# A change to a kernel

A Trainium2 kernel in raw Bass. Each change is traced through the code before it is run; then its result is given, and at the end why.

## The inputs

The reference program's inputs, by name, type and shape:

~~~text
x: float32 [8, 256, 128]
cond_8: float32 [8, 8]
L0_cond_W_base: float32 [128, 128]
L0_cond_b_base: float32 [128]
L0_cond_As: float32 [8, 16, 128]
L0_cond_Bs: float32 [8, 128, 16]
L0_ffn_ln1_w: float32 [128]
L0_ffn_ln1_b: float32 [128]
L0_ffn_ln2_w: float32 [128]
L0_ffn_ln2_b: float32 [128]
L0_ffn_smha_sim: float32 [128, 8]
L0_ffn_smha_gates: float32 [8]
L0_ffn_q_proj: float32 [8, 128, 128]
L0_ffn_k_proj: float32 [8, 128, 128]
L0_ffn_v_proj: float32 [8, 128, 128]
L0_ffn_o_proj: float32 [8, 128, 128]
L0_ffn_moe_sim: float32 [128, 8]
L0_ffn_moe_gates: float32 [8]
L0_ffn_w1: float32 [8, 128, 128]
L0_ffn_w2: float32 [8, 128, 128]
L1_cond_W_up: float32 [8, 256, 128]
L1_cond_b_up: float32 [8, 256]
L1_cond_W_gate: float32 [8, 256, 128]
L1_cond_b_gate: float32 [8, 256]
L1_cond_W_down: float32 [8, 128, 256]
L1_cond_b_down: float32 [8, 128]
L1_ffn_wg: float32 [128, 16]
L1_ffn_bg: float32 [16]
L1_ffn_w1: float32 [16, 128, 32]
L1_ffn_b1: float32 [16, 32]
L1_ffn_w2: float32 [16, 32, 128]
L1_ffn_b2: float32 [16, 128]
L1_ffn_gamma: float32 [128]
L1_ffn_beta: float32 [128]
L2_cond_skill_gate: float32 [8, 128, 512]
L2_cond_skill_up: float32 [8, 128, 512]
L2_cond_skill_down: float32 [8, 512, 128]
L2_cond_shared_gate: float32 [128, 512]
L2_cond_shared_up: float32 [128, 512]
L2_cond_shared_down: float32 [512, 128]
L2_ffn_phi_w: float32 [2048, 128]
L2_ffn_phi_b: float32 [2048]
L2_ffn_expert_w: float32 [64, 128, 128]
L2_ffn_expert_b: float32 [64, 128]
L3_cond_weight: float32 [8, 128, 128]
L3_cond_mask: float32 [128, 128]
L3_cond_bias: float32 [128]
L3_ffn_Wq: float32 [128, 128]
L3_ffn_Wk_c: float32 [128, 32]
L3_ffn_Wv_c: float32 [128, 32]
L3_ffn_Wk: float32 [32, 128]
L3_ffn_Wv: float32 [32, 128]
L3_ffn_Wo: float32 [128, 128]
L3_ffn_W_shared_in: float32 [128, 512]
L3_ffn_W_shared_out: float32 [256, 128]
L3_ffn_W1_shared: float32 [128, 512]
L3_ffn_W2_experts: float32 [8, 256, 128]
L3_ffn_Wg_gate: float32 [128, 2]
L3_ffn_We_gate: float32 [128, 8]
L3_ffn_group_bias: float32 [2]
L3_ffn_expert_bias: float32 [8]
L3_ffn_norm1_w: float32 [128]
L3_ffn_norm2_w: float32 [128]
~~~

## The kernel

This version passes the check below. Parts that the changes do not touch are left out, as marked.

~~~python
import numpy as np
import concourse.bass as bass
from concourse import mybir
from contextlib import ExitStack
F32 = mybir.dt.float32
BF16 = mybir.dt.bfloat16
U32 = mybir.dt.uint32
I32 = mybir.dt.int32
ALU = mybir.AluOpType
ACT = mybir.ActivationFunctionType
X = mybir.AxisListType.X
P = 128
T = 256
K = 2
NB = 8
U = 2
NI = NB // U
E = 8
# ... lines 19 to 25 left out
HALF = 1024
# ... lines 27 to 32 stand in the diff
def _constants():
    cols = []
    def put(name, a):
        a = np.asarray(a, np.float32)
        full = np.zeros((P, a.shape[1]), np.float32)
        full[:a.shape[0]] = a
        at = sum(c.shape[1] for c in cols)
        CONSTS[name] = (at, at + a.shape[1], a.shape[0])
        cols.append(full)
# ... lines 42 to 49 left out
    ang = np.arange(T, dtype=np.float32)[:, None] * inv[None]
    d = k % DH
# ... lines 52 to 60 stand in the diff
    put("selG", ((k[:, None] % 32 < 8) & (k[:, None] % 4 == np.arange(4 * P)[None] // P)))
    put("ones3", np.ones((3, P)))
# ... lines 63 to 75 stand in the diff
    GTR1.2 MH1.2 SPR1.2 O1.3 MOE.2 GTR0.4 NT1.3 UG0.2 SPR0.4 LOG1.3 COND.5 UG1.2 MH0.3 DN.2 MH1.3 NT0.5 QK.4
    GTR1.3 L1G.2 LOG0.5 SPR1.3 VT.4 SC.4 MOE.3 PT.4 GTR0.5 UG0.3 AT.4 SPR0.5 COND.6 O1.4 UG1.3 QK.5 DN.3 NT1.4
    SC.5 L1G.3 NT0.6 LOG1.4 VT.5 PT.5 MH0.4 GTR1.4 MH1.4 AT.5 LOG0.6 SPR1.4 O1.5 MOE.4 GTR0.6 NT1.5 UG0.4 SPR0.6
    LOG1.5 COND.7 UG1.4 MH0.5 MH1.5 DN.4 QK.6 L1G.4 GTR1.5 NT0.7 SC.6 SPR1.5 VT.6 PT.6 LOG0.7 MOE.5 AT.6 GTR0.7
# ... lines 80 to 86 stand in the diff
    QKC.4 GTR1.3 LX.2 VC.4 GX0.5 EX.4 PTC.4 GTR0.5 SI0.3 RW0.5 RW1.5 SI1.3 QKC.5 DN.3 AF1.4 AF0.6 EX.5 LX.3
    GX1.4 VC.5 PTC.5 GU0.4 GTR1.4 GU1.4 GX0.6 GTR0.6 AF1.5 SI0.4 RW0.6 RW1.6 SI1.4 GU0.5 GU1.5 GX1.5 DN.4 QKC.6
# ... lines 89 to 95 stand in the diff
    S8B0.3 GB0.4 S8B1.3 S8M0.2 GE0.4 S8M1.2 LN1.3 NH1.3 X1.2 HM0.2 GA1.3 LN0.5 S8A0.4 HM1.2 S8A1.4 NH0.5 GB1.3
    GE1.3 LA.2 L1.2 S8M0.3 GA0.5 S8M1.3 GB0.5 MXA.4 GE0.5 X1.3 S8B0.4 S8B1.4 S8A0.5 HM0.3 S8A1.5 LN0.6 LN1.4
# ... lines 98 to 209 left out
class Signals:
    def __init__(self, sem):
        self.stores_left = sem("stores_left")
# ... lines 213 to 224 stand in the diff
        self.inputs1 = sem("inputs1")
# ... lines 226 to 250 left out
        self.gate_ready = sem("gate_ready")
        self.gate_T = sem("gate_T")
        self.gateT_ready = sem("gateT_ready")
# ... lines 254 to 267 left out
        self.l1_diff = sem("l1_diff")
# ... lines 269 to 275 stand in the diff
        self.phib_ready = sem("phib_ready")
# ... lines 277 to 367 left out
def build(nc, A, out):
    with ExitStack() as ctx:
# ... lines 370 to 373 left out
        PS = [ctx.enter_context(nc.psum_tensor(f"ps{u}", [P, 4, 512], F32)) for u in range(U)]
        PF = [PS[u][:, :, :].rearrange("p b c -> p (b c)") for u in range(U)]
        cst = sb("cst", [P, NF32])
        cbf = sb("cbf", [P, NBF], BF16)
        cpart = sb("cpart", [P, 2])
        condc = sb("condc", [P, NB, E])
        def con(name):
            a, b, rows = CONSTS[name]
# ... lines 382 to 384 left out
        def con_all_rows(name):
            a, b, _ = CONSTS[name]
            return cbf[:, a - NF32:b - NF32]
        ident, identb = con("ident"), sb("identb", [P, P], BF16)
        ones = con("ones")
# ... lines 390 to 396 stand in the diff
                n = int(np.prod(shape[1:]))
# ... lines 398 to 409 left out
        cond = sb("cond", [P, NB, E])
        top = sb("top", [P, NB, 8])
        idx = sb("idx", [P, NB, 8], U32)
        sumb = sb("sumb", [P, NB])
        wsel = sb("wsel", [P, NB, 2])
        x2R, uR = sb("x2R", [P, NB, T]), sb("uR", [P, NB, T])
# ... lines 416 to 428 left out
        yT = per_stream("yT", [P, K, P])
# ... lines 430 to 446 stand in the diff
        def gate_pairs(shape):
# ... lines 448 to 457 stand in the diff
        gss, grn, glow, gtop = (gate_pairs([P, K]) for _ in range(4))
# ... lines 459 to 465 stand in the diff
        attT = [ta([P, 384]) for _ in range(U)]
# ... lines 467 to 570 left out
                step(name, int(b))
# ... lines 572 to 604 stand in the diff
            def step_a(n, b):
                u = b % 2
                if n == "LE":
                    e = sp.value_load(idx[0:1, b, 0:1], min_val=0, max_val=E - 1)
                    if b >= 2:
                        sp.wait_ge(s.y1_ready, at(b - 2))
                    sp.dma_start(wexp[u], A["l1_experts"][e]).then_inc(second[u], 16)
            walk(ORDER_A["SP"], step_a)
            sp.wait_ge(s.a_done, 1)
            sp.dma_start(l1b2, A["l1b2"]).then_inc(s.l1b2_loaded, 16)
# ... lines 615 to 634 left out
            def step_d(n, b):
                u = b % 2
                if n == "ST":
                    sp.wait_ge(s.out_ready, at(b))
                    sp.dma_start(out[b], xC[u][:, :]).then_inc(out_stored[u], 16)
# ... lines 640 to 643 left out
            for u in range(2):
                sp.wait_ge(out_stored[u], 16 * NI)
            sp.sem_inc(s.stores_left, 1)
# ... lines 647 to 664 stand in the diff
                u = b % 2
                if n == "COND":
                    if b == 0:
# ... lines 668 to 677 stand in the diff
                        pe.wait_ge(s.nT_ready, nth("DVE", "NH0 NH1", f"NH{g}.{b}"))
                        for k in range(K):
# ... lines 680 to 685 stand in the diff
                        pe.wait_ge(s.sq_ready, nth("ACT", "AF0 AF1", f"AF{g}.{b}"))
# ... lines 687 to 689 left out
                        last.then_inc(s.logit_mm, 1)
# ... lines 691 to 700 stand in the diff
                            pe.wait_ge(s.gelu_ready, at(b, 2, 1))
                        for h in range(2):
                            for c in range(4):
                                row = slice(32 * c, 32 * c + 32)
                                last = mm(wide[:, c, h * T:(h + 1) * T], selR[row, h, :], gateR[g][row, :], start=True, stop=True)
# ... lines 706 to 712 stand in the diff
                        for e in range(E):
# ... lines 714 to 716 left out
                    last.then_inc(s.qk_mm, 1)
# ... lines 718 to 724 stand in the diff
                        for e in range(E):
# ... lines 726 to 792 left out
                if n == "L1G":
                    pe.wait_ge(s.y1_ready, at(b))
                    for k in range(K):
# ... lines 796 to 802 stand in the diff
                    pe.wait_ge(s.route_ready, 1)
# ... lines 804 to 813 left out
            selM = con("selM").rearrange("k (j p) -> k j p", j=4)
# ... lines 815 to 957 left out
            def step_d(n, b):
                u = b % 2
                if n[:2] == "CL":
# ... lines 961 to 977 left out
# ... lines 978 to 983 stand in the diff
# ... lines 984 to 990 left out
                if n == "S":
                    pe.wait_ge(s.x3_ready, at(b))
                    mm(low[:, 0, T:2 * T], wb3[:, b, :], x2R[:, b, :], start=True, stop=True).then_inc(s.s_mm, 1)
# ... lines 994 to 1138 left out
            walk(ORDER_BD["PE"], step_bd)
# ... lines 1140 to 1158 stand in the diff
                u = b % 2
                for g in range(2):
                    bank = (front, back)[g]
                    if n == f"AF{g}":
                        act.wait_ge(s.nT_T, nth("PE", "NT0 NT1", f"NT{g}.{b}"))
                        if b >= 2:
                            act.wait_ge(s.logit_mm, nth("PE", "LOG0 LOG1", f"LOG{g}.{b - 2}"))
# ... lines 1166 to 1171 left out
                        act.drain().then_inc(s.nC_ready, 1)
                        av(nsq[g][u][:, :], nrm[g][u][:, :], ACT.Square).then_inc(s.sq_ready, 1)
                    if n == f"GX{g}":
                        act.wait_ge(s.gdiff, nth("DVE", "GB0 GB1", f"GB{g}.{b}"))
                        av(gd[g][u], gd[g][u], ACT.Exp).then_inc(s.gexp, 1)
                    if n == f"GTR{g}":
# ... lines 1178 to 1184 stand in the diff
                        if b >= 2:
                            act.wait_ge(s.attn_scaled, at(b - 2, 2, 1))
                        av(rwB[u][:, 4 * h:4 * h + 4, :].rearrange("p e t -> p (e t)"),
                           wide[:, 2 * h:2 * h + 2, :].rearrange("p c t -> p (c t)"), ACT.Copy).then_inc(s.gateB_ready, 1)
                    if n == f"GU{h}":
                        act.wait_ge(s.moe_hid, at(b, 2, h))
                        if b >= 2:
# ... lines 1192 to 1197 stand in the diff
                        act.wait_ge(s.score_mm, at(b - 2))
                    av(qkC[u].rearrange("p a t -> p (a t)"), mid, ACT.Copy).then_inc(s.qk_ready, 1)
                if n == "VC":
# ... lines 1201 to 1203 left out
                    av(vT[u].rearrange("p k d -> p (k d)"), tail[:, 0:T], ACT.Copy).then_inc(s.v_ready, 1)
# ... lines 1205 to 1209 left out
                if n == "PTC":
# ... lines 1211 to 1213 left out
                    av(attT[u], mid[:, 0:3 * P], ACT.Copy).then_inc(s.probT_ready, 1)
# ... lines 1215 to 1223 left out
                if n == "LX":
# ... lines 1225 to 1231 stand in the diff
                    act.wait_ge(s.l1_hid_mm, at(b, 2, h))
# ... lines 1233 to 1283 left out
            def step_d(n, b):
                u = b % 2
                if n[:2] == "CL":
# ... lines 1287 to 1292 left out
                    av(eC[u][:, 2 * a:2 * a + 2, :].rearrange("p a t -> p (a t)"), low[:, a % 2, :],
                       ACT.Exp).then_inc(s.eC_ready, 1)
                if n == "S":
# ... lines 1296 to 1298 left out
                    if b >= 2:
# ... lines 1300 to 1306 stand in the diff
                    if b >= 2:
                        act.wait_ge(s.attn_mm, NB + at(b - 2, 2, 1))
                    av(V3[u].rearrange("p t h d -> p (t h) d")[:, :, 0:DH], low[:, 1, 0:T].rearrange("p (h d) -> p h d", d=DH),
                       ACT.Copy).then_inc(s.v_ready, 1)
                if n == "NM":
                    act.wait_ge(s.nm_T, at(b))
                    av(nmT, scores[:, 0, 0:P].bitcast(BF16), ACT.Copy).then_inc(s.nmT_ready, 1)
# ... lines 1314 to 1356 left out
        def _(dve):
            V = nc.vector
            dr = dve.drain
            def rsqrt(y, v, t):
# ... lines 1361 to 1365 left out
                for _ in range(3):
# ... lines 1367 to 1369 left out
                    V.tensor_tensor(t, t, v, ALU.mult)
# ... lines 1371 to 1431 stand in the diff
                    full = [P, K, E]
                    if n == f"LN{g}":
                        src = bank[:, 0:T].rearrange("p (k d) -> p k d", k=K)
# ... lines 1435 to 1464 left out
                    if n == f"GB{g}":
                        L, D, S, m8, low0, top0 = gl_[g][u], gd[g][u], gs_[g][u], gm_[g][u], glow[g][u], gtop[g][u]
# ... lines 1467 to 1477 left out
                        V.scalar_tensor_tensor(D, L, 0.0, top0.unsqueeze(2).to_broadcast(full), ALU.max,
                                               ALU.subtract).then_inc(s.gdiff, 1)
# ... lines 1480 to 1482 left out
                        V.tensor_tensor(L, L, low0.unsqueeze(2).to_broadcast(full), ALU.is_gt)
# ... lines 1484 to 1490 stand in the diff
                            dve.wait_ge(s.gate_T, nth("PE", "GTR0 GTR1", f"GTR{g}.{b - 2}"))
# ... lines 1492 to 1494 left out
                        dr()
# ... lines 1496 to 1503 stand in the diff
                        dve.wait_ge(s.gateB_ready, at(b, 2, h))
# ... lines 1505 to 1513 left out
                    if n == f"S8M{h}":
                        dve.wait_ge(s.gate_bc, nth("PE", "SPR0 SPR1", f"SPR1.{b}"))
                        V.tensor_tensor(S8m[u][:, half, :], S8m[u][:, half, :],
                                        wide[:, 2 * h:2 * h + 2, :].rearrange("p c (e t) -> p (c e) t", t=T),
# ... lines 1518 to 1523 stand in the diff
                    dr()
                    V.tensor_reduce(mx[u][:, 0:1], att[u][:, 0:P], X, ALU.max, negate=True)
                    V.tensor_reduce(mx[u][:, 1:2], att[u][:, P:3 * P], X, ALU.max, negate=True).then_inc(s.mx_ready, 1)
                if n == "X1":
                    dve.wait_ge(s.moe_mm, at(b))
                    V.tensor_tensor(x2R[:, b, :], tail[:, 0:T], x2R[:, b, :], ALU.add).then_inc(s.x1_ready, 1)
                for j in range(2):
                    if n == f"HM{j}":
                        dve.wait_ge(s.silu_ready, at(b, 2, j))
                        V.scalar_tensor_tensor(h1[u][:, j, :], tail[:, T:2 * T], wexp[u][:, 3 * T + 2 + j:3 * T + 3 + j],
                                               h1[u][:, j, :], ALU.add, ALU.mult).then_inc(s.hid1_ready, 1)
# ... lines 1535 to 1590 left out
            V.tensor_scalar(route, route, float(NB), None, ALU.mult)
# ... lines 1592 to 1598 stand in the diff
                V.match_replace(rR, rm8, rR, -1.0)
# ... lines 1600 to 1606 left out
            def step_b(n, b):
# ... lines 1608 to 1685 left out
                for h in range(2):
# ... lines 1687 to 1703 left out
                    if n == f"JA{h}":
                        dve.wait_ge(s.c_loaded, 16 * len(c_loads))
                        dve.wait_ge(s.yt_mm, h + 1)
                        V.tensor_tensor(ytl[:, 8 * h:8 * h + 8, :],
                                        high[:, 2 * h:2 * h + 2, :].rearrange("p c (t d) -> p (c t) d", d=P),
                                        ebb[:, 8 * h:8 * h + 8, :], ALU.add).then_inc(s.yt_ready, 1)
            low, scores = PS[0], PS[1]
            def step_d(n, b):
                u = b % 2
# ... lines 1713 to 1718 stand in the diff
                    dr()
                    V.tensor_tensor(csF[:, 0:512], csF[:, 0:512], csF[:, 512:1024], ALU.add)
                    dr()
                    V.tensor_tensor(csumS[:, :], csF[:, 0:T], csF[:, T:2 * T], ALU.add).then_inc(s.csum_ready, 1)
# ... lines 1723 to 1837 left out
                if n == "OUT":
# ... lines 1839 to 1841 left out
                    V.tensor_tensor(xC[u][:, :], x3, low[:, 3, 0:T], ALU.add).then_inc(s.out_ready, 1)
# ... lines 1843 to 1845 left out
            walk(ORDER_BD["DVE"], step_bd)
# ... lines 1847 to 1853 stand in the diff
            def step_a(n, b):
                u = b % 2
                for g in range(2):
                    if n == f"RA{g}":
                        pool.wait_ge(s.zn_stats, nth("DVE", "LN0 LN1", f"LN{g}.{b}"))
                        G.tensor_scalar(lnva[g][u], lnmv[g][u][:, :, 1], EPS, None, ALU.add)
                        pool.drain()
                        G.tensor_tensor(lnrs[g][u], lnva[g][u], half_neg, ALU.pow).then_inc(s.zn_rstd, 1)
                    if n == f"RG{g}":
# ... lines 1863 to 1869 stand in the diff
                        if j < 2:
                            G.tensor_tensor(phib, phib, phib_parts[:, j, :], ALU.subtract)
                            pool.drain()
                    pool.dma_start(phib_d.rearrange("j (p q) -> p j q", q=16), phib_parts[:, :, :]).then_inc(s.parts_stored, 16)
                if n == "PX":
                    pool.wait_ge(s.consts_bf, 1)
                    G.tensor_copy(selPx[0:64], con("selP").unsqueeze(1).to_broadcast([64, ST, P]))
                    pool.drain()
                    G.memset(mcR[64:67, :, :], 1.0)
                    pool.drain()
# ... lines 1880 to 1886 left out
            pool.drain().then_inc(s.phib_ready, 1)
# ... lines 1888 to 1890 left out
            def step_b(n, b):
                u = b % 2
                if n == "RSZ":
                    pool.wait_ge(s.zn_stats, 2 * NB + at(b))
                    G.tensor_scalar(varz[u], mv[u][:, :, 1], EPS, None, ALU.add)
                    pool.drain()
                    G.tensor_tensor(rstd[u][:, :], varz[u], half_neg, ALU.pow).then_inc(s.zn_rstd, 1)
                for h in range(2):
                    half = slice(8 * h, 8 * h + 8)
                    if n == f"JR{h}":
                        pool.wait_ge(s.xn_pre, h + 1)
                        G.tensor_scalar(var16[:, half], mv16[:, half, 1], EPS, None, ALU.add)
                        pool.drain()
                        G.tensor_tensor(rstd16[:, half], var16[:, half], neg16, ALU.pow).then_inc(s.yr_ready, 1)
# ... lines 1905 to 1910 stand in the diff
                    w = w3raw[:, b:b + 1, :].to_broadcast(batches)
                    G.tensor_tensor(wb3[:, :, :] if b == 0 else w3y[:, :, :], w, y, ALU.mult)
                if n == "WA" and b > 0:
                    pool.drain()
# ... lines 1915 to 1924 left out
            def step_d(n, b):
                u = b % 2
                if n == "CSA":
# ... lines 1928 to 1930 left out
                    G.tensor_tensor(csA, eC[u][:, 0:4, :].rearrange("p a t -> p (a t)"),
                                    eC[u][:, 4:8, :].rearrange("p a t -> p (a t)"), ALU.add).then_inc(s.cs_pool, 1)
                if n == "CSB":
                    pool.wait_ge(s.eC_ready, at(b, 8, 5))
# ... lines 1935 to 1940 stand in the diff
                    G.tensor_tensor(qm[u], qR.unsqueeze(1).to_broadcast([P, 4, T]),
                                    con("headg").unsqueeze(2).to_broadcast([P, 4, T]), ALU.mult).then_inc(s.qm_ready, 1)
                if n == "RS1":
                    pool.wait_ge(s.ss1_ready, at(b))
                    G.tensor_scalar(msq, ss, 1.0 / P, RMS_EPS, ALU.mult, ALU.add)
                    pool.drain()
# ... lines 1947 to 1958 left out
def kernel(**kw):
# ... lines 1960 to 1963 left out
    rows = lambda a: np.ascontiguousarray(np.broadcast_to(a.reshape(1, -1), (P, a.size)))
    mid = lambda a: np.ascontiguousarray(a.transpose(1, 0, 2))
    l1, l2, l3 = "L1_ffn_", "L2_cond_", "L3_ffn_"
# ... lines 1967 to 1986 left out
    A_np = {
        "x": v["x"].transpose(0, 2, 1),
# ... lines 1989 to 2001 stand in the diff
        "l1b1": v[l1 + "b1"].reshape(4, P).T, "l1b2": own_rows,
# ... lines 2003 to 2018 left out
    A = {n: nc.dram_tensor("in_" + n, a.shape, F32, kind="ExternalInput").ap() for n, a in A_np.items()}
# ... lines 2020 to 2023 left out
~~~

## The check

Each version is built for the chip and then run in the instruction-level simulator with its race detector on. The run must end, and the outputs must be finite and agree with the reference within bounds. A version can fail by a data race, a semaphore race, a deadlock, NaN or inf, wrong values, a read of memory that it has not written, or a refusal by the build. The simulator fills memory that was never written with NaN and refuses most reads of bytes that still belong to an earlier tile.

## Change 1, to the kernel above

~~~diff
--- before.py
+++ after.py
@@ -27,6 +27,7 @@
 NSLOT = 64
 PSLOT = 32
 ST = 16
+HEADW = 4 * P + NB + 4 + 4 * 8 + 2 * 16
 SCALE0 = float(1.0 / np.sqrt(np.float32(P)))
 SCALE3 = float(1.0 / np.sqrt(np.float32(DH)))
 CONSTS = {}
@@ -52,9 +53,9 @@
     put("cos", np.cos(ang)[:, d // 2].T)
     put("sin", np.sin(ang)[:, d // 2].T * np.where(d % 2 == 0, -1, 1)[:, None])
     put("headg", (k[:, None] % 32 // DH == np.arange(4)[None]))
-    put("selR", (k[:, None] % 32 == 2 * (k[:, None] // 32) + np.arange(2 * P)[None] // P))
     put("rowb", (k[:, None] // 16 == np.arange(NB)[None]))
     c4 = np.arange(4 * P)[None]
+    put("selR", (k[:, None] % 32 < 3 * E) & (k[:, None] % E == 2 * (k[:, None] // 32) + np.arange(2 * P)[None] // P))
     put("selM", (k[:, None] % 16 == 4 * (c4 // P) + c4 % P // 32))
     put("selD", (np.arange(64)[:, None] % 32 == np.arange(HALF)[None] // PSLOT))
     put("selP", (np.arange(64)[:, None] % PSLOT == k[None] % PSLOT))
@@ -63,13 +64,13 @@
     put("later", np.tril(np.ones((3, 2)), -1))
     return np.concatenate(cols, 1)
 _CONST_ARRAY = _constants()
-NF32 = CONSTS["selM"][0]
+NF32 = CONSTS["selR"][0]
 NBF = CONSTS["ones3"][1] - NF32
 ORDER_A = {
     "SP": """
     LE.0 LE.1 LE.2 LE.3 LE.4 LE.5 LE.6 LE.7""",
     "PE": """
-    COND.0 NT0.0 LOG0.0 GTR0.0 COND.1 SPR0.0 NT0.1 QK.0 LOG0.1 SC.0 VT.0 PT.0 GTR0.1 AT.0 SPR0.1 COND.2 O1.0
+    COND.0 WM.0 NT0.0 LOG0.0 GTR0.0 COND.1 SPR0.0 NT0.1 QK.0 LOG0.1 SC.0 VT.0 PT.0 GTR0.1 AT.0 SPR0.1 COND.2 O1.0
     QK.1 VT.1 NT1.0 SC.1 NT0.2 LOG1.0 LOG0.2 PT.1 MH0.0 AT.1 MH1.0 GTR1.0 SPR1.0 O1.1 MOE.0 GTR0.2 NT1.1 UG0.0
     COND.3 SPR0.2 LOG1.1 UG1.0 MH0.1 NT0.3 MH1.1 DN.0 QK.2 LOG0.3 GTR1.1 L1G.0 SC.2 SPR1.1 VT.2 PT.2 GTR0.3 AT.2
     MOE.1 SPR0.3 O1.2 UG0.1 QK.3 UG1.1 NT1.2 COND.4 SC.3 DN.1 LOG1.2 L1G.1 MH0.2 NT0.4 VT.3 PT.3 LOG0.4 AT.3
@@ -80,7 +81,7 @@
     UG0.5 SPR0.7 O1.6 UG1.5 QK.7 DN.5 NT1.6 SC.7 L1G.5 LOG1.6 VT.7 PT.7 MH0.6 AT.7 MH1.6 GTR1.6 SPR1.6 O1.7
     MOE.6 NT1.7 UG0.6 LOG1.7 MH0.7 UG1.6 MH1.7 GTR1.7 DN.6 SPR1.7 L1G.6 MOE.7 UG0.7 UG1.7 DN.7 L1G.7""",
     "ACT": """
-    AF0.0 GX0.0 GTR0.0 RW0.0 RW1.0 AF0.1 QKC.0 EX.0 GX0.1 VC.0 PTC.0 GTR0.1 RW0.1 RW1.1 QKC.1 VC.1 AF1.0 AF0.2
+    AF0.0 GX0.0 RX.0 CV.0 GTR0.0 RW0.0 RW1.0 AF0.1 QKC.0 EX.0 GX0.1 VC.0 PTC.0 GTR0.1 RW0.1 RW1.1 QKC.1 VC.1 AF1.0 AF0.2
     EX.1 PTC.1 GX1.0 GU0.0 GU1.0 GTR1.0 GX0.2 GTR0.2 AF1.1 SI0.0 RW0.2 RW1.2 SI1.0 GU0.1 AF0.3 GX1.1 GU1.1 DN.0
     QKC.2 GTR1.1 LX.0 GX0.3 EX.2 VC.2 PTC.2 GTR0.3 RW0.3 RW1.3 SI0.1 QKC.3 SI1.1 AF1.2 DN.1 EX.3 LX.1 AF0.4
     GX1.2 GU0.2 VC.3 PTC.3 GTR1.2 GU1.2 GX0.4 GTR0.4 AF1.3 SI0.2 RW0.4 RW1.4 SI1.2 GU0.3 DN.2 GU1.3 GX1.3 AF0.5
@@ -89,7 +90,7 @@
     GTR1.5 AF0.7 LX.4 EX.6 VC.6 PTC.6 GX0.7 GTR0.7 SI0.5 RW0.7 RW1.7 SI1.5 QKC.7 DN.5 AF1.6 EX.7 LX.5 GX1.6 VC.7
     PTC.7 GU0.6 GU1.6 GTR1.6 AF1.7 SI0.6 GU0.7 GX1.7 SI1.6 GTR1.7 GU1.7 DN.6 LX.6 SI0.7 SI1.7 DN.7 LX.7""",
     "DVE": """
-    LN0.0 NH0.0 GA0.0 GB0.0 GE0.0 LN0.1 S8A0.0 NH0.1 S8A1.0 GA0.1 MXA.0 GB0.1 GE0.1 S8B0.0 S8B1.0 S8A0.1 LN0.2
+    LN0.0 WB.0 NH0.0 WF.0 GA0.0 GB0.0 RCA.0 GE0.0 LN0.1 RCB.0 S8A0.0 NH0.1 S8A1.0 GA0.1 MXA.0 GB0.1 GE0.1 S8B0.0 S8B1.0 S8A0.1 LN0.2
     S8A1.1 NH0.2 LN1.0 NH1.0 MXA.1 GA1.0 GB1.0 GA0.2 GE1.0 S8B0.1 GB0.2 S8B1.1 S8M0.0 GE0.2 S8M1.0 LN1.1 NH1.1
     X1.0 LN0.3 HM0.0 GA1.1 S8A0.2 NH0.3 S8A1.2 HM1.0 GB1.1 GE1.1 GA0.3 LA.0 GB0.3 MXA.2 S8M0.1 GE0.3 S8M1.1 L1.0
     S8B0.2 S8B1.2 X1.1 S8A0.3 S8A1.3 LN1.2 HM0.1 NH1.2 HM1.1 LN0.4 MXA.3 GA1.2 NH0.4 LA.1 GB1.2 L1.1 GE1.2 GA0.4
@@ -213,12 +214,13 @@
         self.setup_loaded = sem("setup_loaded")
         self.w0_loaded = sem("w0_loaded")
         self.consts_loaded = sem("consts_loaded")
+        self.spread_loaded = sem("spread_loaded")
+        self.qk_loaded = sem("qk_loaded")
         self.cond_diff = sem("cond_diff")
         self.consts_bf = sem("consts_bf")
         self.setup_ready = sem("setup_ready")
         self.setup_mm = sem("setup_mm")
         self.weff_ready = sem("weff_ready")
-        self.sim_ready = sem("sim_ready")
         self.sig_exp = sem("sig_exp")
         self.route_cond_ready = sem("route_cond_ready")
         self.inputs0 = sem("inputs0")
@@ -269,7 +271,6 @@
         self.l1_exp = sem("l1_exp")
         self.route_ready = sem("route_ready")
         self.route_T = sem("route_T")
-        self.route_copied = sem("route_copied")
         self.mask_ready = sem("mask_ready")
         self.b_loaded = sem("b_loaded")
         self.l1b2_loaded = sem("l1b2_loaded")
@@ -390,7 +391,6 @@
         cos, sin = con("cos"), con("sin")
         arena_words = 35396
         arena = sb("arena", [P, arena_words])
-        cbf_f32 = arena[:, arena_words - NBF:arena_words]
         def region(first=0):
             at = [first]
             def take(shape, dt=F32):
@@ -430,17 +430,21 @@
         sqC = per_stream("sqC", [P, T])
         ta = region(NB * P + 2 * HALF + 8 * P + 4 + 2 * P + 2 + 12 * P)
         w0 = {n: ta([P, E, P]) for n in ("q", "k", "v", "o", "w1", "w2")}
-        ascat, bscat, wbaseT = ta([P, P]), ta([P, P]), ta([P, P])
-        bbase = ta([P, P])
-        w16 = ta([P, NB])
+        head = ta([P, HEADW])
+        head_at = [0]
+        def in_head(n):
+            head_at[0] += n
+            return head[:, head_at[0] - n:head_at[0]]
+        ascat, bscat, wbaseT, bbase = (in_head(P) for _ in range(4))
+        w16, lnp = in_head(NB), in_head(4)
+        sims = [in_head(E) for _ in range(2)]
+        gsig = [in_head(E) for _ in range(2)]
+        wg1, bg1 = in_head(16), in_head(16)
+        assert head_at[0] == HEADW
         bsw = ta([P, NB, P])
         weff = ta([P, NB, P])
-        lnp = ta([P, 4])
-        sims = [ta([P, E]) for _ in range(2)]
         simsq = ta([P, 2, E])
         simn, simt = ta([P, 2 * E]), ta([P, 2 * E])
-        gsig = [ta([P, E]) for _ in range(2)]
-        wg1, bg1 = ta([P, 16]), ta([P, 16])
         EXPW = 3 * T + 5
         wexp = [ta([P, EXPW]) for _ in range(U)]
         hsT = [yT[0][:, :, :], yT[1][:, :, :], ta([P, K, P])]
@@ -448,10 +452,10 @@
             return [[ta(shape) for _ in range(U)] for _ in range(2)]
         nhT = [nT, [xC[u][:, :].rearrange("p (k d) -> p k d", k=K) for u in range(U)]]
         nrm, nsq = [nC, x1C], [sqC, y1C]
-        gate_words = bsw.rearrange("p b o -> p (b o)")
-        gate4 = [[bsw[:, 4 * g + 2 * u:4 * g + 2 * u + 2, :].rearrange("p k (c r) -> p k c r", c=4) for u in range(U)]
+        gate_words = ta([P, 4 * P])
+        gate4 = [[gate_words[:, (2 * g + u) * P:(2 * g + u + 1) * P].bitcast(BF16).rearrange("p (k c r) -> p k c r", k=K, c=4) for u in range(U)]
                  for g in range(2)]
-        gateR = [ta([P, T]) for _ in range(2)]
+        gateR = [ta([P, T], BF16) for _ in range(2)]
         selR = con("selR").rearrange("k (h p) -> k h p", h=2)
         lnst, lnmv, lnva, lnrs = (gate_pairs(w) for w in ([P, K, 6], [P, K, 2], [P, K], [P, K]))
         gl_, gd, gs_, gm_ = (gate_pairs([P, K, E]) for _ in range(4))
@@ -459,7 +463,9 @@
         l1s, l1d, l1m, l1t = ta([P, K, 16]), ta([P, K, 16]), ta([P, K, 8]), ta([P, K])
         rwB = [ta([P, E, T]) for _ in range(U)]
         S8a = [ta([P, E, T]) for _ in range(U)]
-        S8m = [ta([P, E, T]) for _ in range(U)]
+        both8m = ta([P, U * E * T])
+        S8m = [both8m[:, u * E * T:(u + 1) * E * T].rearrange("p (e t) -> p e t", e=E) for u in range(U)]
+        cbf_f32 = both8m[:, 0:NBF]
         qkC = [ta([P, 2, T]) for _ in range(U)]
         vT = [ta([P, K, P]) for _ in range(U)]
         att = [ta([P, 384]) for _ in range(U)]
@@ -572,33 +578,32 @@
         def nth(engine, steps, word):
             words = ORDER_A[engine].split()
             return sum(w.split(".")[0] in steps.split() for w in words[:words.index(word) + 1])
-        setup_loads = []
-        def arriving(dst, name):
-            setup_loads.append((dst, A[name]))
         w0_loads = [(w0[n], "L0_" + k) for n, k in (("q", "q_proj"), ("k", "k_proj"), ("v", "v_proj"), ("o", "o_proj"),
                                                     ("w1", "w1"), ("w2", "w2"))]
-        arriving(cst[:, :], "consts_f")
-        for dst, n in ((ascat, "As"), (bscat, "Bs"), (wbaseT, "W_baseT"), (bbase, "b_base"), (w16, "cond16"),
-                       (lnp, "ln"), (sims[0], "smha_sim"), (sims[1], "moe_sim"), (gsig[0], "smha_gates"),
-                       (gsig[1], "moe_gates"), (wg1, "wg1"), (bg1, "bg1"), (cond[:, :, :], "cond_bc"),
-                       (condc[:, :, :], "cond_bc")):
-            arriving(dst, n)
+        FIRST = CONSTS["causal"][0]
+        SPREAD = CONSTS["samep"][0]
         b_loads = [(l1w1, "l1w1"), (l1w2, "l1w2"), (l1b1, "l1b1"), (l1g, "l1g"), (shw, "shared"),
                    (phiC, "phiC"), (phib, "phib"), (w3raw[:, :, :], "w3"), (mask3[:, :], "mask3")]
         c_loads = [(ebb, "expert_b")]
         d_loads = [(b3c, "bias3"), (wq, "Wq"), (wqs, "Wqs"), (wk, "Wk"),
                    (wks, "Wks"), (wkcT, "Wk_cT"), (wvcT, "Wv_cT"), (wv, "Wv"), (wo3, "Wo"), (wsi, "W_si"), (w1s, "W1_s"),
                    (wso, "W_so"), (w2e, "W2_e"), (wge, "Wge"), (bge, "bge"), (n1w, "n1w"), (n2w, "n2w")]
+        all_b = 16 * (len(b_loads) + 1)
         block = ctx.enter_context(nc.Block())
         @block.sync
         def _(sp):
-            for dst, src in setup_loads:
-                sp.dma_start(dst, src).then_inc(s.setup_loaded, 16)
-            sp.dma_start(x2R[:, 0, :], A["x"][0]).then_inc(s.inputs0, 16)
-            for b in range(1, NB):
-                sp.dma_start(x2R[:, b, :], A["x"][b]).then_inc(s.inputs1, 16)
-            for dst, src in w0_loads:
+            sp.dma_start(head, A["head"]).then_inc(s.setup_loaded, 16)
+            sp.dma_start(cst[:, 0:FIRST], A["consts_f"][:, 0:FIRST]).then_inc(s.setup_loaded, 16)
+            for dst, src in w0_loads[:2]:
+                sp.dma_start(dst, A[src]).then_inc(s.qk_loaded, 16)
+            for dst in (cond, condc):
+                sp.dma_start(dst[:, :, :], A["cond_bc"]).then_inc(s.spread_loaded, 16)
+            sp.dma_start(cst[:, FIRST:SPREAD], A["consts_f"][:, FIRST:SPREAD]).then_inc(s.spread_loaded, 16)
+            sp.dma_start(cbf_f32, A["consts_b"]).then_inc(s.consts_loaded, 16)
+            sp.dma_start(cpart[:, :], A["consts_p"]).then_inc(s.consts_loaded, 16)
+            for dst, src in w0_loads[2:]:
                 sp.dma_start(dst, A[src]).then_inc(s.w0_loaded, 16)
+            sp.dma_start(cst[:, SPREAD:], A["consts_f"][:, SPREAD:]).then_inc(s.b_loaded, 16)
             for dst, n in b_loads:
                 sp.dma_start(dst, A[n]).then_inc(s.b_loaded, 16)
             sp.wait_ge(s.route_cond_ready, 1)
@@ -647,18 +652,12 @@
         @block.tensor
         def _(pe):
             mm, tr = nc.tensor.matmul, nc.tensor.transpose
-            all_setup = 16 * len(setup_loads)
-            pe.wait_ge(s.setup_loaded, all_setup)
+            pe.wait_ge(s.setup_loaded, 32)
             pe.wait_ge(s.setup_ready, 1)
-            for h in range(2):
-                last = mm(PF[0][:, h * 512:(h + 1) * 512], ascat,
-                          bsw[:, 4 * h:4 * h + 4, :].rearrange("p b o -> p (b o)"), start=True, stop=True)
-            last.then_inc(s.setup_mm, 1)
+            mm(PF[0][:, 0:P], ascat, bsw[:, 0, :], start=True, stop=True).then_inc(s.setup_mm, 1)
             pe.wait_ge(s.setup_ready, 2)
             mm(PF[1][:, 0:2 * E], ones, simsq.rearrange("p a e -> p (a e)"), start=True, stop=True).then_inc(s.setup_mm, 1)
             pe.wait_ge(s.weff_ready, 1)
-            pe.wait_ge(s.sim_ready, 1)
-            pe.wait_ge(s.consts_bf, 1)
             wide, narrow = PS[0], PS[1]
             front, back, mid, tail = (narrow[:, j, :] for j in range(4))
             def step_a(n, b):
@@ -668,10 +667,16 @@
                         pe.wait_ge(s.inputs0, 16)
                     else:
                         pe.wait_ge(s.inputs1, 16 * (NB - 1))
+                        pe.wait_ge(s.weff_ready, 3)
                         pe.wait_ge(s.gateT_ready, nth("ACT", "GTR0 GTR1", f"GTR0.{b - 1}"))
                     for k in range(K):
                         last = mm(front[:, k * P:(k + 1) * P], x2R[:, b, k * P:(k + 1) * P], weff[:, b, :], start=True, stop=True)
                     last.then_inc(s.cond0_mm, 1)
+                if n == "WM":
+                    pe.wait_ge(s.setup_ready, 3)
+                    for lo, hi in ((1, 4), (4, 8)):
+                        last = mm(PF[0][:, lo * P:hi * P], ascat, bsw[:, lo:hi, :].rearrange("p b o -> p (b o)"), start=True, stop=True)
+                    last.then_inc(s.setup_mm, 1)
                 for g in range(2):
                     bank = (front, back)[g]
                     if n == f"NT{g}":
@@ -680,6 +685,8 @@
                             last = tr(bank[:, T + k * P:T + (k + 1) * P], nhT[g][u][:, k, :], ident)
                         last.then_inc(s.nT_T, 1)
                     if n == f"LOG{g}":
+                        if b == 0:
+                            pe.wait_ge(s.weff_ready, 2)
                         pe.wait_ge(s.nC_ready, nth("ACT", "AF0 AF1", f"AF{g}.{b}"))
                         for k in range(K):
                             mm(bank[:, k * 16:k * 16 + E], nrm[g][u][:, k * P:(k + 1) * P], sims[g], start=True, stop=True)
@@ -691,10 +698,14 @@
                     if n == f"GTR{g}":
                         pe.wait_ge(s.gate_ready, nth("DVE", "GE0 GE1", f"GE{g}.{b}"))
                         for k in range(K):
-                            last = tr(bank[:, T + k * P:T + (k + 1) * P], gate4[g][u][:, k].rearrange("p c r -> p (c r)"), ident)
+                            last = tr(bank[:, T:T + P].bitcast(BF16)[:, k * P:(k + 1) * P],
+                                      gate4[g][u][:, k].rearrange("p c r -> p (c r)"), identb[:, :])
                         last.then_inc(s.gate_T, 1)
                     if n == f"SPR{g}":
                         pe.wait_ge(s.gateT_ready, nth("ACT", "GTR0 GTR1", f"GTR{g}.{b}"))
+                        if g == 0 and b == 0:
+                            pe.wait_ge(s.consts_bf, 16 // 16)
+                            pe.wait_ge(s.weff_ready, 3)
                         if g == 0 and b >= 2:
                             pe.wait_ge(s.hid_scaled, at(b - 2, 2, 1))
                         if g == 1:
@@ -706,7 +717,7 @@
                         last.then_inc(s.gate_bc, 1)
                 if n == "QK":
                     if b == 0:
-                        pe.wait_ge(s.w0_loaded, 16 * len(w0_loads))
+                        pe.wait_ge(s.qk_loaded, 32)
                     else:
                         pe.wait_ge(s.attn_scaled, at(b - 1, 2, 1))
                     for j, w in enumerate(("q", "k")):
@@ -718,7 +729,7 @@
                 if n == "VT":
                     pe.wait_ge(s.scaled0, at(b, 2, 1))
                     if b == 0:
-                        pe.wait_ge(s.w0_loaded, 16 * len(w0_loads))
+                        pe.wait_ge(s.w0_loaded, 16 * len(w0_loads[2:]))
                     if b >= 2:
                         pe.wait_ge(s.l1_diff, at(b - 2))
                     for k in range(K):
@@ -796,7 +807,8 @@
                         last = mm(tail[:, k * 16:(k + 1) * 16], uR[:, b, k * P:(k + 1) * P], wg1, start=True, stop=True)
                     last.then_inc(s.l1_logit_mm, 1)
             walk(ORDER_A["PE"], step_a)
-            pe.wait_ge(s.b_loaded, 16 * len(b_loads))
+            pe.wait_ge(s.b_loaded, all_b)
+            pe.wait_ge(s.consts_bf, 1)
             pe.wait_ge(s.a_done, 1)
             for b in range(NB):
                 if b == 3:
@@ -978,6 +990,8 @@
                     last.then_inc(s.cl_mm, 1)
                 if n == "CSUM":
                     pe.wait_ge(s.csum_ready, at(b))
+                    if b == 0:
+                        pe.wait_ge(s.b_loaded, all_b)
                     mm(low[:, 0, 0:T], con("samep"), csumS[:, :], start=True, stop=True).then_inc(s.csum_mm, 1)
                 if n[0] == "Y":
                     q = int(n[1])
@@ -1140,19 +1154,13 @@
         @block.scalar
         def _(act):
             av = nc.scalar.activation
-            act.dma_start(cbf_f32, A["consts_b"]).then_inc(s.consts_loaded, 16)
-            act.dma_start(cpart[:, :], A["consts_p"]).then_inc(s.consts_loaded, 16)
-            act.wait_ge(s.consts_loaded, 32)
-            av(cbf[:, :], cbf_f32, ACT.Copy)
-            act.wait_ge(s.setup_loaded, 16 * len(setup_loads))
-            av(identb[:, :], ident, ACT.Copy).then_inc(s.consts_bf, 1)
+            act.dma_start(x2R[:, 0, :], A["x"][0]).then_inc(s.inputs0, 16)
+            for b in range(1, NB):
+                act.dma_start(x2R[:, b, :], A["x"][b]).then_inc(s.inputs1, 16)
+            act.wait_ge(s.setup_loaded, 32)
             for g in range(2):
                 last = av(gsig[g], gsig[g], ACT.Exp, scale=-1.0)
             last.then_inc(s.sig_exp, 1)
-            act.wait_ge(s.cond_diff, 1)
-            av(cond[:, :, :], cond[:, :, :], ACT.Exp)
-            av(wsel[:, :, :], wsel[:, :, :], ACT.Exp).then_inc(s.sig_exp, 1)
-            act.drain()
             wide, narrow = PS[0], PS[1]
             front, back, mid, tail = (narrow[:, j, :] for j in range(4))
             def step_a(n, b):
@@ -1178,7 +1186,7 @@
                         act.wait_ge(s.gate_T, nth("PE", "GTR0 GTR1", f"GTR{g}.{b}"))
                         if b > 0:
                             act.wait_ge(s.gate_bc, nth("PE", "SPR0 SPR1", f"SPR{g}.{b - 1}"))
-                        av(gateR[g], bank[:, T:2 * T], ACT.Copy).then_inc(s.gateT_ready, 1)
+                        av(gateR[g], bank[:, T:T + P].bitcast(BF16), ACT.Copy).then_inc(s.gateT_ready, 1)
                 for h in range(2):
                     if n == f"RW{h}":
                         act.wait_ge(s.gate_bc, nth("PE", "SPR0 SPR1", f"SPR0.{b}"))
@@ -1192,6 +1200,14 @@
                             act.wait_ge(s.moe_mm, at(b - 2))
                         av(S8m[u][:, 4 * h:4 * h + 4, :].rearrange("p e t -> p (e t)"),
                            wide[:, 2 * h:2 * h + 2, :].rearrange("p c t -> p (c t)"), ACT.Gelu).then_inc(s.gelu_ready, 1)
+                if n == "RX":
+                    act.wait_ge(s.cond_diff, 1)
+                    av(cond[:, :, :], cond[:, :, :], ACT.Exp)
+                    av(wsel[:, :, :], wsel[:, :, :], ACT.Exp).then_inc(s.sig_exp, 1)
+                if n == "CV":
+                    act.wait_ge(s.consts_loaded, 32)
+                    av(cbf[:, :], cbf_f32, ACT.Copy)
+                    av(identb[:, :], ident, ACT.Copy).then_inc(s.consts_bf, 1)
                 if n == "QKC":
                     act.wait_ge(s.qk_mm, at(b))
                     if b >= 2:
@@ -1225,7 +1241,7 @@
                     act.wait_ge(s.l1_diff, at(b))
                     av(l1d, l1d, ACT.Exp).then_inc(s.l1_exp, 1)
             walk(ORDER_A["ACT"], step_a)
-            act.wait_ge(s.b_loaded, 16 * len(b_loads))
+            act.wait_ge(s.b_loaded, all_b)
             low, high = PS[0], PS[1]
             for b in range(NB):
                 for h in range(2):
@@ -1300,7 +1316,7 @@
                         act.wait_ge(s.o_mm, NB + at(b - 2))
                     av(sC[u][:, :], low[:, 0, T:2 * T], ACT.Identity, bias=b3c).then_inc(s.sC_ready, 1)
                     if b == 0:
-                        act.wait_ge(s.setup_mm, 3)
+                        act.wait_ge(s.setup_mm, 4)
                         av(wkv.rearrange("p a d -> p (a d)"), scores[:, 2, 0:3 * P], ACT.Copy).then_inc(s.weff3_ready, 1)
                 if n == "V":
                     act.wait_ge(s.v_mm, NB + at(b))
@@ -1371,61 +1387,68 @@
                     dr()
                     V.scalar_tensor_tensor(y, t, 1.5, y, ALU.add, ALU.mult)
                 dr()
-            dve.wait_ge(s.setup_loaded, 16 * len(setup_loads))
-            for b in range(NB):
-                last = V.tensor_scalar(bsw[:, b, :], bscat, w16[:, b:b + 1], 2.0, ALU.mult, ALU.mult)
-            last.then_inc(s.setup_ready, 1)
+            dve.wait_ge(s.setup_loaded, 32)
+            V.tensor_scalar(bsw[:, 0, :], bscat, w16[:, 0:1], 2.0, ALU.mult, ALU.mult).then_inc(s.setup_ready, 1)
             for g in range(2):
                 last = V.tensor_tensor(simsq[:, g, :], sims[g], sims[g], ALU.mult)
             last.then_inc(s.setup_ready, 1)
-            for b in range(NB):
-                V.max(top[:, b, :], cond[:, b, :])
-            dr()
-            for b in range(NB):
-                V.max_index(idx[:, b, :], top[:, b, :], cond[:, b, :])
-            dr()
-            bcE = [P, NB, E]
-            V.tensor_tensor(cond[:, :, :], cond[:, :, :], top[:, :, 0:1].to_broadcast(bcE), ALU.subtract)
-            V.tensor_tensor(wsel[:, :, :], top[:, :, 0:2], top[:, :, 0:1].to_broadcast([P, NB, 2]), ALU.subtract)
-            dr().then_inc(s.cond_diff, 1)
-            dve.wait_ge(s.sig_exp, 2)
-            V.reduce_sum(sumb[:, :], cond[:, :, :], X)
-            dr()
-            V.reciprocal(sumb[:, :], sumb[:, :])
-            dr()
-            V.tensor_tensor(wsel[:, :, :], wsel[:, :, :], sumb[:, :].unsqueeze(2).to_broadcast([P, NB, 2]), ALU.mult)
-            dr()
-            V.reduce_sum(sumb[:, :], wsel[:, :, :], X)
-            dr()
-            V.reciprocal(sumb[:, :], sumb[:, :])
-            dr()
-            V.tensor_tensor(wsel[:, :, :], wsel[:, :, :], sumb[:, :].unsqueeze(2).to_broadcast([P, NB, 2]), ALU.mult)
-            dr()
-            V.tensor_scalar(top[:, :, 2:4], wsel[:, :, :], 1.0 / 12, None, ALU.mult)
-            dr()
-            V.scalar_tensor_tensor(wsel[:, :, :], wsel[:, :, :], 1.0 - 1.0 / 12, top[:, :, 2:4], ALU.mult, ALU.add)
-            dr().then_inc(s.route_cond_ready, 1)
+            dve.wait_ge(s.sig_exp, 1)
             for g in range(2):
                 V.tensor_scalar(gsig[g], gsig[g], 1.0, None, ALU.add)
             dr()
             for g in range(2):
                 V.reciprocal(gsig[g], gsig[g])
-            dr()
             dve.wait_ge(s.setup_mm, 1)
-            V.tensor_tensor(weff, PF[0][:, 0:1024].rearrange("p (b o) -> p b o", b=NB),
-                            wbaseT.unsqueeze(1).to_broadcast([P, NB, P]), ALU.add)
-            dr().then_inc(s.weff_ready, 1)
+            V.tensor_tensor(weff[:, 0, :], PF[0][:, 0:P], wbaseT, ALU.add).then_inc(s.weff_ready, 1)
             dve.wait_ge(s.setup_mm, 2)
             V.tensor_scalar(simn, PF[1][:, 0:2 * E], 1e-24, None, ALU.max)
             rsqrt(simsq.rearrange("p a e -> p (a e)"), simn, simt)
             for g in range(2):
-                V.tensor_tensor(sims[g], sims[g], simsq[:, g, :], ALU.mult)
-            dr().then_inc(s.sim_ready, 1)
+                last = V.tensor_tensor(sims[g], sims[g], simsq[:, g, :], ALU.mult)
+            last.then_inc(s.weff_ready, 1)
             wide, narrow = PS[0], PS[1]
             front, back, mid, tail = (narrow[:, j, :] for j in range(4))
             def step_a(n, b):
                 u = b % 2
                 hs = hsT[b % 3]
+                bcE = [P, NB, E]
+                if n == "WB":
+                    for j in range(1, NB):
+                        last = V.tensor_scalar(bsw[:, j, :], bscat, w16[:, j:j + 1], 2.0, ALU.mult, ALU.mult)
+                    last.then_inc(s.setup_ready, 1)
+                if n == "WF":
+                    dve.wait_ge(s.setup_mm, 3)
+                    V.tensor_tensor(weff[:, 1:NB, :], PF[0][:, P:NB * P].rearrange("p (b o) -> p b o", b=NB - 1),
+                                    wbaseT.unsqueeze(1).to_broadcast([P, NB - 1, P]), ALU.add).then_inc(s.weff_ready, 1)
+                if n == "RCA":
+                    dve.wait_ge(s.spread_loaded, 48)
+                    for j in range(NB):
+                        V.max(top[:, j, :], cond[:, j, :])
+                    dr()
+                    for j in range(NB):
+                        V.max_index(idx[:, j, :], top[:, j, :], cond[:, j, :])
+                    dr()
+                    V.tensor_tensor(cond[:, :, :], cond[:, :, :], top[:, :, 0:1].to_broadcast(bcE), ALU.subtract)
+                    V.tensor_tensor(wsel[:, :, :], top[:, :, 0:2], top[:, :, 0:1].to_broadcast([P, NB, 2]), ALU.subtract)
+                    dr().then_inc(s.cond_diff, 1)
+                if n == "RCB":
+                    dve.wait_ge(s.sig_exp, 2)
+                    V.reduce_sum(sumb[:, :], cond[:, :, :], X)
+                    dr()
+                    V.reciprocal(sumb[:, :], sumb[:, :])
+                    dr()
+                    V.tensor_tensor(wsel[:, :, :], wsel[:, :, :], sumb[:, :].unsqueeze(2).to_broadcast([P, NB, 2]), ALU.mult)
+                    dr()
+                    V.reduce_sum(sumb[:, :], wsel[:, :, :], X)
+                    dr()
+                    V.reciprocal(sumb[:, :], sumb[:, :])
+                    dr()
+                    V.tensor_tensor(wsel[:, :, :], wsel[:, :, :], sumb[:, :].unsqueeze(2).to_broadcast([P, NB, 2]), ALU.mult)
+                    dr()
+                    V.tensor_scalar(top[:, :, 2:4], wsel[:, :, :], 1.0 / 12, None, ALU.mult)
+                    dr()
+                    V.scalar_tensor_tensor(wsel[:, :, :], wsel[:, :, :], 1.0 - 1.0 / 12, top[:, :, 2:4], ALU.mult, ALU.add)
+                    dr().then_inc(s.route_cond_ready, 1)
                 for g in range(2):
                     bank = (front, back)[g]
                     ps = bank[:, 0:32].rearrange("p (k c) -> p k c", k=K)
@@ -1484,7 +1507,7 @@
                         dr()
                         V.scalar_tensor_tensor(S, S, 0.0, L, ALU.is_gt, ALU.mult)
                     if n == f"GE{g}":
-                        D, S, den1 = gd[g][u], gs_[g][u], glow[g][u]
+                        D, S, den1, parts = gd[g][u], gs_[g][u], glow[g][u], gate4[g][u]
                         dr()
                         dve.wait_ge(s.gexp, nth("ACT", "GX0 GX1", f"GX{g}.{b}"))
                         if b >= 2:
@@ -1496,8 +1519,16 @@
                         V.reciprocal(den1, den1)
                         dr()
                         four = [P, K, 4, E]
-                        V.tensor_tensor(gate4[g][u][:, :, :, 0:E], D.unsqueeze(2).to_broadcast(four),
-                                        den1.unsqueeze(2).unsqueeze(3).to_broadcast(four), ALU.mult).then_inc(s.gate_ready, 1)
+                        V.tensor_tensor(D, D, den1.unsqueeze(2).to_broadcast([P, K, E]), ALU.mult)
+                        dr()
+                        V.tensor_copy(parts[:, :, :, 0:E], D.unsqueeze(2).to_broadcast(four))
+                        dr()
+                        V.tensor_tensor(D, D, parts[:, :, 0, 0:E], ALU.subtract)
+                        dr()
+                        V.tensor_copy(parts[:, :, :, E:2 * E], D.unsqueeze(2).to_broadcast(four))
+                        dr()
+                        V.tensor_tensor(parts[:, :, :, 2 * E:3 * E], D.unsqueeze(2).to_broadcast(four),
+                                        parts[:, :, :, E:2 * E], ALU.subtract).then_inc(s.gate_ready, 1)
                 for h in range(2):
                     half = slice(4 * h, 4 * h + 4)
                     if n == f"S8A{h}":
@@ -1518,6 +1549,8 @@
                                         ALU.mult).then_inc(s.hid_scaled, 1)
                 if n == "MXA":
                     dve.wait_ge(s.score_mm, at(b))
+                    if b == 0:
+                        dve.wait_ge(s.spread_loaded, 48)
                     if b >= 2:
                         dve.wait_ge(s.prob_T, at(b - 2))
                     V.scalar_tensor_tensor(att[u], mid[:, 0:3 * P], SCALE0, con("causal"), ALU.mult, ALU.add)
@@ -1592,7 +1625,7 @@
             dr().then_inc(s.route_ready, 1)
             dve.wait_ge(s.route_T, 1)
             V.tensor_copy(rR, PF[0][:, 0:T])
-            dr().then_inc(s.route_copied, 1)
+            dr()
             for _ in range(T // 2 // 8):
                 V.max(rm8, rR)
                 dr()
@@ -1713,6 +1746,8 @@
                 x3 = x2R[:, b, :]
                 if n == "CSUM":
                     dr()
+                    if b == 0:
+                        dve.wait_ge(s.b_loaded, all_b)
                     dve.wait_ge(s.cs_pool, at(b, 2, 1))
                     dve.wait_ge(s.eC_ready, at(b, 8, 7))
                     V.tensor_tensor(csF, csA, eC[u][:, 12:16, :].rearrange("p a t -> p (a t)"), ALU.add)
@@ -1847,7 +1882,6 @@
         @block.gpsimd
         def _(pool):
             G = nc.gpsimd
-            pool.wait_ge(s.setup_mm, 1)
             G.memset(neg16, -0.5)
             G.memset(gate_words, 0.0)
             pool.drain()
@@ -1863,7 +1897,7 @@
                         pool.wait_ge(s.ss_ready, nth("DVE", "GA0 GA1", f"GA{g}.{b}"))
                         G.tensor_tensor(grn[g][u], gss[g][u], half_neg, ALU.pow).then_inc(s.rn_ready, 1)
                 if n == "PH":
-                    pool.wait_ge(s.b_loaded, 16 * len(b_loads))
+                    pool.wait_ge(s.b_loaded, all_b)
                     for j in range(3):
                         G.tensor_copy(phib_parts[:, j, :], phib)
                         pool.drain()
@@ -1905,6 +1939,7 @@
                 batches = [P, NB, P]
                 if n == "W":
                     if b == 0:
+                        pool.wait_ge(s.spread_loaded, 48)
                         G.tensor_tensor(w3raw[:, :, :], w3raw[:, :, :], mask3[:, :].unsqueeze(1).to_broadcast([P, E, P]), ALU.mult)
                     pool.drain()
                     y = condc[:, :, b:b + 1].to_broadcast(batches)
@@ -1935,6 +1970,8 @@
                     pool.drain()
                     G.tensor_tensor(csA, csA, eC[u][:, 8:12, :].rearrange("p a t -> p (a t)"), ALU.add).then_inc(s.cs_pool, 1)
                 if n == "QM":
+                    if b == 0:
+                        pool.wait_ge(s.b_loaded, all_b)
                     pool.wait_ge(s.rope_done, at(b, 4, 1))
                     if b >= 2:
                         pool.wait_ge(s.st_mm, at(b - 2, 4, 3))
@@ -1989,13 +2026,13 @@
         "L0_q_proj": mid(f["ffn_q_proj"]), "L0_k_proj": mid(f["ffn_k_proj"]), "L0_v_proj": mid(f["ffn_v_proj"]),
         "L0_o_proj": mid(f["ffn_o_proj"]), "L0_w1": mid(f["ffn_w1"]), "L0_w2": mid(f["ffn_w2"]),
         "consts_f": ca[:, :NF32], "consts_b": ca[:, NF32:NF32 + NBF], "consts_p": ca[:, NF32 + NBF:],
-        "As": f["cond_As"].reshape(P, P), "Bs": f["cond_Bs"].transpose(0, 2, 1).reshape(P, P),
-        "W_baseT": f["cond_W_base"].T, "b_base": rows(f["cond_b_base"]),
-        "cond16": np.repeat(v["cond_8"].T, 16, axis=0),
-        "ln": np.stack([f["ffn_ln1_w"], f["ffn_ln1_b"], f["ffn_ln2_w"], f["ffn_ln2_b"]], 1),
-        "smha_sim": f["ffn_smha_sim"], "moe_sim": f["ffn_moe_sim"],
-        "smha_gates": rows(f["ffn_smha_gates"]), "moe_gates": rows(f["ffn_moe_gates"]),
-        "wg1": v[l1 + "wg"], "bg1": rows(v[l1 + "bg"]), "cond_bc": rows(v["cond_8"]).reshape(P, NB, E),
+        "head": np.concatenate([
+            f["cond_As"].reshape(P, P), f["cond_Bs"].transpose(0, 2, 1).reshape(P, P), f["cond_W_base"].T,
+            rows(f["cond_b_base"]), np.repeat(v["cond_8"].T, 16, axis=0),
+            np.stack([f["ffn_ln1_w"], f["ffn_ln1_b"], f["ffn_ln2_w"], f["ffn_ln2_b"]], 1),
+            f["ffn_smha_sim"], f["ffn_moe_sim"], rows(f["ffn_smha_gates"]), rows(f["ffn_moe_gates"]),
+            v[l1 + "wg"], rows(v[l1 + "bg"])], 1),
+        "cond_bc": rows(v["cond_8"]).reshape(P, NB, E),
         "l1_experts": experts, "skills": skills, "shared": shared,
         "l1w1": v[l1 + "w1"].transpose(1, 0, 2).reshape(P, 4, P),
         "l1w2": v[l1 + "w2"].reshape(4, P, P).transpose(1, 0, 2),
~~~

### Trace

**1. Hunks in diff order.**
- `HEADW` = 512+8+4+32+32 = 588 words.
- `selR` moves after `rowb` with a `% 32 < 3 * E` mask. `NF32` now starts at `selR`, so it joins the bf16 constants.
- Orders: PE gains `WM.0`, ACT gains `RX.0 CV.0`, DVE gains `WB WF RCA RCB`.
- Semaphores: `spread_loaded` and `qk_loaded` added; `sim_ready` and `route_copied` removed.
- SBUF: `head` replaces eleven buffers; `cbf_f32` moves into `both8m`; `gate_words` becomes its own buffer of bf16 views; `gateR` becomes bf16.
- SP: loads are split over five semaphores. ACT issues the x loads.
- PE: setup has one small weight matmul (`PF[0][:, 0:P]`) and the norm matmul (`PF[1][:, 0:2 * E]`). Waits on `sim_ready` and `consts_bf` are dropped. `GTR` uses `identb`.
- ACT: RX and CV become steps; `GTR` copies a bf16 bitcast.
- DVE: the setup is shortened and its rest becomes steps; GE splits the gate into three bf16 parts.
- Pool: its `setup_mm` wait goes; waits for late constants are added.

**2. Constants.** The put order is now headg, rowb, selR, selM, selD, selP, selG, ones3. Printed bf16 widths are 256+512+1024+128+512+128 = 2560. `both8m` holds 2·8·256 = 4096 words, so `cbf_f32` fits. Does S8m get overwritten before the conversion reads it? S8m's first writer is `GU0.0` on ACT, later in the same in-order list than `CV.0`. PE and DVE use S8m after that. The staging is closed by PE's `consts_bf` wait in `SPR0.0`, whose `gate_bc` increment ACT waits for in `RW0.0`, ahead of `GU0.0`.

**3. Head layout.** `in_head` order: four P blocks, w16 (8), lnp (4), sims (8, 8), gsig (8, 8), wg1, bg1 (16, 16). The host concatenation has the same order. 512+8+4+16+16+32 = 588; the assert holds. `setup_loaded` receives two DMAs, 32 in total, and the waits ask for the full 32.

**4. Gate split.** Each of four 32-row groups holds three 8-row parts, rows 24–31 zero. The selR mask takes rows 0–23 with `k % E == 2*(k//32) + h`, so the three parts sum to the gate. The transpose writes `bank[:, T:T + P].bitcast(BF16)`, 256 bf16 columns, with bf16 input and output, as a transpose writes its input dtype. Each k writes 128 aligned contiguous elements, an even count. Is `gate_words` zeroed in time? Pool's memset is followed by a drain, then RA/RG; GB on DVE consumes Pool's rn chain before GE. The lines of that wait are left out, but the values are legal and the zeroing no longer depends on `setup_mm` because the buffer is no longer `bsw`.

**5. weff in two parts.** DVE: `weff[:, 0, :]` increments `weff_ready` to 1, sims to 2, `WF` to 3. PE: `COND.0` after 1, `LOG0.0` waits 2, `COND.1` waits 3. `WM.0` waits `setup_ready` 3, which comes from `WB.0` after `LN0.0`, which needs only `COND.0`. `WM.0` overwrites PF[0] columns 128–1023 in banks 0 and 1; DVE's earlier read of columns 0–127 finished before `weff_ready` 1. `WF` reads after `setup_mm` 3. SPR0.0 rewrites these banks after `weff_ready` 3. No cycle is seen: RX needs RCA, RCB needs RX, and COND.1 needs ACT's GTR0.0, behind CV and its loads.

**6. The norm matmul's bank.** What now protects the read of the sim norms? PE writes `mm(PF[1][:, 0:2 * E], ones, ...)` and increments `setup_mm` to 2. PE then runs `pe.wait_ge(s.weff_ready, 1)`. The removed line is `pe.wait_ge(s.sim_ready, 1)`.

On DVE the order is: `V.tensor_tensor(weff[:, 0, :], ...).then_inc(s.weff_ready, 1)`, then `dve.wait_ge(s.setup_mm, 2)`, then `V.tensor_scalar(simn, PF[1][:, 0:2 * E], 1e-24, ...)`. The increment that releases PE therefore comes before the read.

PE's next step is `COND.0`: for b = 0 it waits only `inputs0` 16, then writes `front[:, 0:128]` and `front[:, 128:256]` with `start=True`. `front` is `narrow[:, 0, :]` with `narrow = PS[1]`, and `PF[1]` is a flat view of the same `PS[1]`. Both are bank 0, and columns 0–15 are shared by the DVE read.

Could `inputs0` order it? It is a DMA of x, issued by ACT at the very start, and knows nothing of DVE. `setup_ready` 2 comes before the norm matmul. `weff_ready` 2 is waited only at `LOG0.0`, two PE steps after `COND.0` and `NT0.0`. Nothing orders the read of `simn` before `COND.0`'s write. The Trainium skill's PSUM page says that a TensorE write and a VectorE read of one bank and quadrant at once collide, so sharing the bank alone would be a fault; here even the bytes overlap. The two are released by almost the same event, so they run close together in time. The earlier version waited on `sim_ready`, which came after the read. This is a data race.

**7. identb.** Who writes it before PE's `GTR0.0`? Only `CV.0`: `av(identb[:, :], ident, ACT.Copy).then_inc(s.consts_bf, 1)`. PE's list is `COND.0 WM.0 NT0.0 LOG0.0 GTR0.0 COND.1 SPR0.0`; the setup wait on `consts_bf` is gone and its replacement stands in SPR0.0, after GTR0.0. GTR0.0 waits only `gate_ready`, from `GE0.0`. GE0.0 waits `gexp` from `GX0.0`, which precedes RX and CV on ACT; RCA before GE0.0 needs DMA only. So CV.0 may still be waiting on `consts_loaded`, or copying 2560 columns, when the transpose reads `identb`. A second unordered pair, and the bytes may still be NaN fill.

**8. Remaining places.** `qk_loaded` 32 covers q and k; `w0_loaded` counts the remaining four. `spread_loaded` 48 is the sum of three DMAs, and guards cond, condc and causal. `all_b` = 16·10 covers the late constants. `setup_mm` 4 in ACT's S step follows from one extra increment by WM. These counts agree.

**9. Weighing.** Two unordered pairs exist. The earlier is `simn`'s read of PS[1] bank 0 against `COND.0`, in the kernel's first matmuls; the later is `identb` against `GTR0.0`, which could also show up as an unwritten read. Neither has a closing line in print. The forecast is that the race detector stops on the PSUM overlap first, a data race.

Verdict before the run: it fails with a data race (chance of passing: 4 in 100).

### Result

The version failed with a data race.

~~~text
PsumBankConflict: PSUM bank conflict (core 0): PE WRITE(ps1) and the earlier DVE READ(ps1) both use PSUM bank 4, partitions 0-31, and nothing orders them: the earlier instruction is DVE instruction #9 and engine PE is only synchronized with DVE instructions through #8.
Prior Instruction I-7087 : DVE TensorScalarPtr wait:S[setup_mm]>=2 out=[dt.float32@arena_set+14690:[[35396, 128], [1, 16]]] in=[dt.float32@ps1_set:[[2048, 128], [1, 16]], 0.000000000000000000000001] op0=AluOpType.max reverse0=False op1=AluOpType.bypass reverse1=False apply_transpose=False is_tensor_scalar_addr=False is_scalar_tensor_tensor=False is_tensor_tensor_scan=False negate_second_output=False 
Current Instruction I-479 :  PE Matmult wait:S[inputs0]>=16 out=[dt.float32@ps1_set:[[2048, 128], [1, 128]]] in=[dt.float32@arena_set+13650:[[35396, 128], [1, 128]], dt.float32@x2R_set:[[2048, 128], [1, 128]]] start_tensor_calc=True stop_tensor_calc=True tile_size=(128, 128) tile_position=(0, 0) 
~~~

## Trying a fix

Step 6 found this fault: DVE instruction #9, I-7087, is the `simn` read; I-479 is `COND.0`, released through #8, the `weff_ready` increment. Bank 4 is `ps1`'s first. The read must precede that increment. Step 7's slip, `identb` before `GTR0.0`, is mended by moving its wait.

~~~diff
--- before.py
+++ after.py
@@ -697,4 +697,6 @@
                         last.then_inc(s.logit_mm, 1)
                     if n == f"GTR{g}":
+                        if g == 0 and b == 0:
+                            pe.wait_ge(s.consts_bf, 1)
                         pe.wait_ge(s.gate_ready, nth("DVE", "GE0 GE1", f"GE{g}.{b}"))
                         for k in range(K):
@@ -705,5 +707,4 @@
                         pe.wait_ge(s.gateT_ready, nth("ACT", "GTR0 GTR1", f"GTR{g}.{b}"))
                         if g == 0 and b == 0:
-                            pe.wait_ge(s.consts_bf, 16 // 16)
                             pe.wait_ge(s.weff_ready, 3)
                         if g == 0 and b >= 2:
@@ -1399,8 +1400,7 @@
             for g in range(2):
                 V.reciprocal(gsig[g], gsig[g])
-            dve.wait_ge(s.setup_mm, 1)
-            V.tensor_tensor(weff[:, 0, :], PF[0][:, 0:P], wbaseT, ALU.add).then_inc(s.weff_ready, 1)
             dve.wait_ge(s.setup_mm, 2)
             V.tensor_scalar(simn, PF[1][:, 0:2 * E], 1e-24, None, ALU.max)
+            V.tensor_tensor(weff[:, 0, :], PF[0][:, 0:P], wbaseT, ALU.add).then_inc(s.weff_ready, 1)
             rsqrt(simsq.rearrange("p a e -> p (a e)"), simn, simt)
             for g in range(2):
~~~

`weff_ready` 1 now follows the `simn` read in DVE order, so `COND.0` starts after it. The norm matmul needs only `setup_ready` 2, so no cycle arises. `CV.0` needs loads and, through `RX.0`, `RCA.0`, all independent of `GTR0.0`, so its earlier wait cannot deadlock. Semaphore totals stay the same. The remaining risk is a late constant such as `rowb`, `cos` or `sin` read in left-out lines without the new load's wait. Chance of passing: 77 in 100.

The patched version passed the check.

The pass bears out that the three hunks together remove the conflict; only the last, on DVE, orders the `simn` read before `COND.0`, since the moved `consts_bf` wait comes later on PE than `COND.0`. The patched version was not run on a chip. It cures the fault, giving up the overlap of the `weff[:, 0, :]` addition with the norm matmul. The `identb` wait was not tested alone. "The read must precede that increment" is too strict: PE could instead wait for `weff_ready` 2 before `COND.0`, an increment that DVE makes after the read. The risk named for `rowb`, `cos` and `sin` was a guess at left-out lines.

## Why change 1 failed

A wait protects a read only if the awaited increment is ordered after that read. Before the change, `pe.wait_ge(s.sim_ready, 1)` gave this order: DVE made that increment after the read.

A chip can be harmed: the Trainium skill's PSUM page says that a TensorE write and a VectorE read of one bank and quadrant at once raise an error and the read mostly gets wrong data. Chip behaviour is not run.

The trace in hindsight. The forecast before the run was right, and step 6 decided it.

False steps. Step 1: "`head` replaces eleven buffers"; it replaces twelve (four blocks, `w16`, `lnp`, two `sims`, two `gsig`, `wg1`, `bg1`). Step 1: "split over five semaphores"; SP's rewritten loads use six: setup, qk, spread, consts, w0, b. Step 6: "`weff_ready` 2 is waited only at `LOG0.0`, two PE steps after"; `LOG1.0` has that wait too, and `LOG0.0` is three steps after `COND.0`, with `WM.0` between.

Steps 4, 5 and 7 rested partly on left-out DVE lines. No run showed step 7's `identb` fault; the patched version lacks it, since its `GTR0.0` waits `consts_bf` 1.

To carry over. When a change drops a wait whose increment came after a PSUM read, check that another engine's next access to that bank and quadrant still waits, directly or through other engines, for something ordered after that read. An increment by an earlier instruction of the reading engine does not give that order.
